# A change to a kernel

A Trainium2 kernel in Tile. Each change is traced through the code before it is run; then its result is given, and at the end why.

## The inputs

From the reference program:

~~~python
kernel_name = 'mk_adj_seq_d2_adj_512_3ed22e'
def setup_inputs(seed: int = 0):
    np.random.seed(seed)
    _w = jnp.asarray
    def _rec_inputs():
        import jax
        import jax.numpy as jnp
        _gk = jax.random.key(seed)
        x = 7.22e-05 + 1 * jax.random.normal(jax.random.fold_in(_gk, 1), (64, 256, 512), jnp.float32)
        _a = jax.random.bernoulli(jax.random.fold_in(_gk, 2), 0.03125, (64, 256, 256))
        _a = jnp.logical_or(_a, jnp.swapaxes(_a, -1, -2))
        _a = jnp.logical_or(_a, jnp.eye(256, dtype=bool))
        _af = _a.astype(jnp.float32)
        adj = _af
        return x, adj
    x, adj = _rec_inputs()
    def _L0_gnn_setup():
        import jax, jax.numpy as jnp
        import numpy as np
        BS, N, H = (8, 2048, 512)
        NEG_INF = -1000000000.0
        LEAKY_SLOPE = 0.01
        key = jax.random.key(seed)
        ks = jax.random.split(key, 8)
        feats = jax.random.normal(ks[0], (BS, N, H), dtype=jnp.float32)
        adj = jax.random.randint(ks[1], (BS, N, N), 0, 2).astype(jnp.float32)
        adj = jnp.maximum(adj, jnp.eye(N, dtype=jnp.float32)[None])
        s = 1.0 / np.sqrt(H)
        return {'feats': feats, 'adj_mat': adj, 'fc_w': jax.random.normal(ks[2], (H, H), dtype=jnp.float32) * s, 'fc_b': jax.random.normal(ks[3], (H,), dtype=jnp.float32) * s, 'q_w': jax.random.normal(ks[4], (1, H), dtype=jnp.float32) * s, 'q_b': jax.random.normal(ks[5], (1,), dtype=jnp.float32) * s, 'k_w': jax.random.normal(ks[6], (1, H), dtype=jnp.float32) * s, 'k_b': jax.random.normal(ks[7], (1,), dtype=jnp.float32) * s}
    _L0_gnn_all = _L0_gnn_setup()
    _L0_gnn_in = {k: v for k, v in _L0_gnn_all.items() if k in ('fc_w', 'fc_b', 'q_w', 'q_b', 'k_w', 'k_b', )}
    del _L0_gnn_all
    def _L1_gnn_setup():
        import jax, jax.numpy as jnp
        import numpy as np
        NUM_HEADS = 8
        EPS = 1e-09
        key = jax.random.key(seed)
        ks = jax.random.split(key, 8)
        B, N, D = (2, 2048, 512)
        s = 1.0 / np.sqrt(D)
        x = jax.random.normal(ks[0], (B, N, D), dtype=jnp.float32)
        adjacency = jax.random.uniform(ks[1], (B, N, N), dtype=jnp.float32)
        W_q = jax.random.normal(ks[2], (D, D), dtype=jnp.float32) * s
        W_k = jax.random.normal(ks[3], (D, D), dtype=jnp.float32) * s
        W_v = jax.random.normal(ks[4], (D, D), dtype=jnp.float32) * s
        b_q = jnp.zeros((D,), jnp.float32)
        b_k = jnp.zeros((D,), jnp.float32)
        b_v = jnp.zeros((D,), jnp.float32)
        w_g = jax.random.normal(ks[5], (2 * D,), dtype=jnp.float32) * (1.0 / np.sqrt(2 * D))
        b_g = jnp.zeros((), jnp.float32)
        return {'x': x, 'adjacency': adjacency, 'W_q': W_q, 'b_q': b_q, 'W_k': W_k, 'b_k': b_k, 'W_v': W_v, 'b_v': b_v, 'w_g': w_g, 'b_g': b_g}
    _L1_gnn_all = _L1_gnn_setup()
    _L1_gnn_in = {k: v for k, v in _L1_gnn_all.items() if k in ('W_q', 'b_q', 'W_k', 'b_k', 'W_v', 'b_v', 'w_g', 'b_g', )}
    del _L1_gnn_all
    return {
        "x": x,
        "adj": adj,
        "L0_gnn_fc_w": _L0_gnn_in["fc_w"],
        "L0_gnn_fc_b": _L0_gnn_in["fc_b"],
        "L0_gnn_q_w": _L0_gnn_in["q_w"],
        "L0_gnn_q_b": _L0_gnn_in["q_b"],
        "L0_gnn_k_w": _L0_gnn_in["k_w"],
        "L0_gnn_k_b": _L0_gnn_in["k_b"],
        "L1_gnn_W_q": _L1_gnn_in["W_q"],
        "L1_gnn_b_q": _L1_gnn_in["b_q"],
        "L1_gnn_W_k": _L1_gnn_in["W_k"],
        "L1_gnn_b_k": _L1_gnn_in["b_k"],
        "L1_gnn_W_v": _L1_gnn_in["W_v"],
        "L1_gnn_b_v": _L1_gnn_in["b_v"],
        "L1_gnn_w_g": _L1_gnn_in["w_g"],
        "L1_gnn_b_g": _L1_gnn_in["b_g"],
    }
~~~

## The kernel

This version passes the check below. Parts that the changes do not touch are left out, as marked.

~~~python
from contextlib import ExitStack
import concourse.bass as bass
import concourse.tile as tile
from concourse import act_sets
from concourse import mybir
from concourse.bass import ts
from concourse.masks import make_identity
from concourse._compat import with_exitstack
F32 = mybir.dt.float32
I32 = mybir.dt.int32
# ... lines 11 to 17 stand in the diff
@with_exitstack
def kernel_body(
    ctx: ExitStack,
    tc: tile.TileContext,
    x: bass.AP,
    adj: bass.AP,
# ... lines 24 to 34 left out
    b_v: bass.AP,
    w_g: bass.AP,
    b_g: bass.AP,
    out: bass.AP,
):
    nc = tc.nc
# ... lines 41 to 47 stand in the diff
    T = GP * TPG
    TOK = GP * N
    NG = NB // GP
    SCALE = 1.0 / HD**0.5
    HALF = D // 2
    xf = x.rearrange("b n d -> (b n) d")
    af = adj.rearrange("b n m -> (b n) m")
    of = out.rearrange("b n d -> (b n) d")
    const = ctx.enter_context(tc.tile_pool(name="const", bufs=1))
    both = [i for i, a in enumerate(act_sets.SETS) if a.name == "natural_log_exp_and_others"]
    nc.scalar.add_instruction(
        mybir.InstLoadActFuncSet(
            name=nc.get_next_instruction_name(), act_func_set_id=both[0], ins=[], outs=[]
        )
    )
    ident = const.tile([P, P], F32, tag="ident", name="ident")
# ... lines 64 to 76 stand in the diff
        t = pool.tile([P, NC, D], F32, tag=tag, name=tag)
        nc.scalar.dma_start(t, src.rearrange("(c p) d -> p c d", p=P))
        return t
    def transposed_weights(w, pool, psum):
        t = pool.tile([P, NC, D], F32, tag="fcT", name="fcT")
        for hc in range(NC):
            pt = psum.tile([P, 512], F32, tag="bank", name=f"pfc_{hc}")
            for oc in range(NC):
                nc.tensor.transpose(pt[:, ts(oc, P)], w[:, oc, ts(hc, P)], ident)
            nc.vector.tensor_copy(t[:, hc, :], pt)
        return t
    wk_row = const.tile([P, D], F32, tag="wk_row", name="wk_row")
# ... lines 89 to 102 stand in the diff
            )
            psc = main.enter_context(
                tc.tile_pool(name="psc", bufs=2, space=bass.MemoryType.PSUM)
            )
            def bank(name):
# ... lines 108 to 130 stand in the diff
            wq_sb = weights(W_q, "wq", wts)
# ... lines 132 to 141 stand in the diff
                for c in range(NC):
                    nc.vector.tensor_copy(w_b[:, c, :], col[:, c : c + 1].to_broadcast([P, P]))
                pw = bank(f"pw_{n}")
                for oc in range(NC):
                    nc.tensor.matmul(
                        pw, lhsT=w_b[:, oc, :], rhs=fc_nat[:, oc, :],
                        start=(oc == 0), stop=(oc == NC - 1),
                    )
                nc.vector.tensor_copy(w_row, pw)
                pk = bank(f"pk_{n}")
                for oc in range(NC):
                    nc.tensor.matmul(
                        pk[:, 0:1], lhsT=w_b[:, oc, :], rhs=fcb_col[:, oc : oc + 1],
# ... lines 155 to 160 stand in the diff
                a11, a12, a21, a22 = (block(w, f, o) for o, f in ((0, 0), (0, 1), (1, 0), (1, 1)))
                s = wts.tile([P, 3, 2, HALF], F32, tag=f"{name}_s", name=f"{name}_s")
                nc.vector.tensor_tensor(s[:, 1], a11, a21, ALU.subtract)
                nc.vector.tensor_tensor(a21, a21, a22, ALU.add)
                nc.vector.tensor_tensor(s[:, 0], a21, a11, ALU.subtract)
                nc.vector.tensor_tensor(s[:, 2], a12, s[:, 0], ALU.subtract)
                return {1: a11, 2: a12, 3: s[:, 2], 4: a22, 5: a21, 6: s[:, 0], 7: s[:, 1]}
# ... lines 168 to 178 stand in the diff
                    self.rows, self.bias = rows, bias
                def add(self, n, dst, start):
                    l, r = (self.b[n], self.a[n]) if self.rows else (self.a[n], self.b[n])
                    for m in range(2):
                        for k in range(2):
                            nc.tensor.matmul(
                                dst[:, m, :], lhsT=l[:, k, ts(m, P)], rhs=r[:, k, :],
                                start=(start and m == 0 and k == 0), stop=(m == 1 and k == 1),
                                skip_group_check=True,
                            )
                def fresh(self, n):
                    dst = bank(f"{self.name}_{n}").rearrange("p (m k) -> p m k", m=2)
                    self.add(n, dst, True)
                    return dst
                def read(self, dst, src, o):
                    if self.bias is None:
                        nc.scalar.copy(dst, src)
                        return
                    for m in range(2):
                        nc.scalar.activation(
                            dst[:, m], src[:, m], AF.Identity,
                            bias=self.bias[:, 2 * o + m : 2 * o + m + 1],
                        )
                def keep(self, src, o, n):
                    s = four.tile([P, 2, HALF], F32, tag="s", name=f"{self.name}_s{n}")
# ... lines 204 to 218 stand in the diff
                def p7(self):
                    self.r2 = self.fresh(7)
# ... lines 221 to 237 stand in the diff
                    super().__init__(name, a, b, out, True)
                    self.to, self.recip = to, r
                def keep(self, src, o, n):
                    k = n // 4
                    s = four.tile([P, 2, HALF], F32, tag="s", name=f"{self.name}_s{n}")
                    for m in range(2):
                        nc.scalar.mul(s[:, m], src[:, m], self.recip[:, TPG * k + m : TPG * k + m + 1])
                    nc.gpsimd.tensor_tensor(s, s, self.out(o, k), ALU.add)
                    return s
                def sum(self, o, k, src, s):
                    dst = self.to(o, k)
                    for m in range(2):
                        nc.vector.scalar_tensor_tensor(
# ... lines 251 to 258 stand in the diff
            a_k = blocks_of_weights(wk_sb, "wk")
            def dot_rows(src, w_row, init, dst, name):
                junk = one.tile([P, D], F32, tag="junk", name=name)
                nc.vector.tensor_tensor_reduce(
                    out=junk, in0=src, in1=w_row, scale=1.0, scalar=init,
                    op0=ALU.mult, op1=ALU.add, accum_out=dst,
                )
# ... lines 266 to 306 stand in the diff
                        nc.tensor.transpose(
# ... lines 308 to 338 stand in the diff
                    nc.vector.reciprocal(
                        recip0[:, self.g, :], pt.rearrange("p (t r) -> p t r", t=T)[:, :, 0]
# ... lines 341 to 346 stand in the diff
                            nc.tensor.matmul(
                                y[:, ts(gr, N)], lhsT=self.x[:, gr * TPG + j, ts(c, P)],
                                rhs=self.e0[:, gr, j, :],
# ... lines 350 to 404 stand in the diff
                        for pr in range(2):
                            for par in range(2):
                                rows = slice(par * HD, (par + 1) * HD)
                                nc.tensor.matmul(
                                    sc[:, par, pr, :],
                                    lhsT=self.kT[rows, 2 * hg + pr, ts(t, P)],
                                    rhs=self.qT[rows, 2 * hg + pr, ts(gr, N)],
                                    start=True,
                                    stop=True,
# ... lines 414 to 527 stand in the diff
        fc_nat = weights(fc_w, "gfc", pool)
        with tc.tile_pool(name="gwps", bufs=2, space=bass.MemoryType.PSUM) as wps:
            fcT = transposed_weights(fc_nat, pool, wps)
        with tc.For_i(0, NG, 1) as g, ExitStack() as stack:
            one = stack.enter_context(tc.tile_pool(name="gone", bufs=1))
            ps = stack.enter_context(
                tc.tile_pool(name="gps", bufs=4, space=bass.MemoryType.PSUM)
            )
            def bank(name):
                return ps.tile([P, 512], F32, tag="gbank", name=name)
# ... lines 538 to 557 left out
            def dots(src, w_row, init, name):
                dst = tile_of([T], name)
                for t in range(T):
                    junk = tile_of([D], "gjunk")
                    nc.vector.tensor_tensor_reduce(
                        out=junk, in0=src[:, t, :], in1=w_row, scale=1.0, scalar=init,
                        op0=ALU.mult, op1=ALU.add, accum_out=dst[:, t : t + 1],
                    )
                return dst
# ... lines 567 to 591 left out
                nc.vector.tensor_tensor(fpg[:, t, :], pf, w["fcb_row"], ALU.add)
# ... lines 593 to 643 left out
                nc.vector.tensor_tensor(v[:, t, :], pp, w["bv_row"], ALU.add)
            og = tile_of([T, D], "gog")
            for t in range(T):
                j0 = (t // TPG) * TPG
                for h in range(NH):
# ... lines 649 to 665 left out
                    for j in range(TPG):
                        nc.tensor.matmul(
                            o[:, 0:HD], lhsT=eT[:, ts(j, P)], rhs=v[:, j0 + j, ts(h, HD)],
                            start=(j == 0), stop=(j == TPG - 1),
                        )
                    nc.vector.scalar_tensor_tensor(
                        og[:, t, ts(h, HD)], o[:, 0:HD], s1, x1[:, t, ts(h, HD)],
                        ALU.mult, ALU.add,
# ... lines 674 to 685 stand in the diff
    "L1_gnn_W_q", "L1_gnn_b_q", "L1_gnn_W_k", "L1_gnn_b_k", "L1_gnn_W_v", "L1_gnn_b_v",
    "L1_gnn_w_g", "L1_gnn_b_g",
# ... lines 688 to 696 left out
    arrays, args = {}, []
# ... lines 698 to 703 left out
    for i, (shape, dtype) in enumerate(_OUTS):
# ... lines 705 to 711 left out
~~~

## The check

Each version is built for the chip and then run in the instruction-level simulator with its race detector on. The run must end, and the outputs must be finite and agree with the reference within bounds. A version can fail by a data race, a semaphore race, a deadlock, NaN or inf, wrong values, a read of memory that it has not written, or a refusal by the build. The simulator fills memory that was never written with NaN and refuses most reads of bytes that still belong to an earlier tile. Tile gives a tile its slot at its first write; tiles of one tag take their slots in the order in which the code first writes them, while other ready work may be reordered; a deadlock over slots is found when the kernel is built.

## Change 1, to the kernel above

~~~diff
--- before.py
+++ after.py
@@ -11,7 +11,7 @@
 AF = mybir.ActivationFunctionType
 ALU = mybir.AluOpType
 AX = mybir.AxisListType
-PE = mybir.EngineType.PE
+ENGINES = {getattr(mybir.EngineType, e) for e in ("PE", "DVE", "Activation", "Pool", "SP")}
 P = 128
 LOWEST = -3.4028234663852886e38
 R_LOW, R_HIGH = 1e-20, 1e25
@@ -41,7 +41,7 @@
     NB, N, D = x.shape
     NH = 8
     HD = D // NH
-    HA = HD + 1
+    RS = P // 4
     NC = D // P
     TPG = N // P
     GP = 2
@@ -64,13 +64,13 @@
     make_identity(nc, ident)
     eps = const.tile([P, 1], F32, tag="eps", name="eps")
     nc.gpsimd.memset(eps, 1e-9)
-    def column(src, tag):
-        t = const.tile([P, NC], F32, tag=tag, name=tag)
+    def column(src, tag, pool=const):
+        t = pool.tile([P, NC], F32, tag=tag, name=tag)
         nc.scalar.dma_start(t, src.rearrange("(c p) -> p c", p=P))
         return t
-    def row(src, tag):
+    def row(src, tag, pool=const):
         n = src.shape[0]
-        t = const.tile([P, n], F32, tag=tag, name=tag)
+        t = pool.tile([P, n], F32, tag=tag, name=tag)
         nc.scalar.dma_start(t, src.unsqueeze(0).to_broadcast([P, n]))
         return t
     def weights(src, tag, pool):
@@ -89,14 +89,13 @@
     wq_row = const.tile([P, D], F32, tag="wq_row", name="wq_row")
     kqc = const.tile([P, 2], F32, tag="kqc", name="kqc")
     recip0 = const.tile([P, NG, T], F32, tag="recip0", name="recip0")
-    recip1 = const.tile([P, NG, T, NH], F32, tag="recip1", name="recip1")
+    recip1 = const.tile([P, NG, 4, 8], F32, tag="recip1", name="recip1")
     def fast():
         main = ExitStack()
         with main:
             one = main.enter_context(tc.tile_pool(name="one", bufs=1))
             wts = main.enter_context(tc.tile_pool(name="wts", bufs=1))
             two = main.enter_context(tc.tile_pool(name="two", bufs=2))
-            three = main.enter_context(tc.tile_pool(name="three", bufs=3))
             four = main.enter_context(tc.tile_pool(name="four", bufs=4))
             ps = main.enter_context(
                 tc.tile_pool(name="ps", bufs=4, space=bass.MemoryType.PSUM)
@@ -108,23 +107,22 @@
                 return ps.tile([P, 512], F32, tag="bank", name=name)
             def pair(name):
                 return psc.tile([P, 2, 512], F32, tag="pair", name=name)
-            def load(g):
+            def load_adj(g):
+                a_sb = one.tile([P, T, N], F32, tag="adj", name=f"adj_{g}")
+                nc.sync.dma_start(a_sb, af[ts(g, TOK), :].rearrange("(t p) m -> p t m", p=P))
+                return a_sb
+            def load_x(g):
                 x_sb = one.tile([P, T, D], F32, tag="x", name=f"x_{g}")
                 nc.sync.dma_start(x_sb, xf[ts(g, TOK), :].rearrange("(t p) d -> p t d", p=P))
-                a_sb = one.tile([P, T, N], F32, tag="adj", name=f"adj_{g}")
-                nc.sync.dma_start(a_sb, af[ts(g, TOK), :].rearrange("(t p) m -> p t m", p=P))
-                return x_sb, a_sb
-            loaded = {0: load(0)}
-            v = const.tile([P, T, NH, HA], F32, tag="v", name="v")
-            nc.gpsimd.memset(v[:, :, :, HD:HA], 1.0)
-            ones = const.tile([P, P // T], F32, tag="ones", name="ones")
+                return x_sb
+            x_0, adj_0 = load_x(0), load_adj(0)
+            ones = const.tile([P, RS], F32, tag="ones", name="ones")
             nc.gpsimd.memset(ones, 1.0)
             fc_nat = one.tile([P, T, D], F32, tag="xT", name="fc_nat")
             nc.scalar.dma_start(fc_nat, fc_w.rearrange("(c p) h -> p c h", p=P))
             kw_col = column(k_w.rearrange("a h -> (a h)"), "kw_col")
             qw_col = column(q_w.rearrange("a h -> (a h)"), "qw_col")
             fcb_col = column(fc_b, "fcb_col")
-            fcb_row = row(fc_b, "fcb_row")
             qb = row(q_b, "qb")
             kb = row(k_b, "kb")
             wv_sb = weights(W_v, "wv", wts)
@@ -132,10 +130,10 @@
             wk_sb = weights(W_k, "wk", wts)
             bq_col = column(b_q, "bq_col")
             bk_col = column(b_k, "bk_col")
-            bv_row = row(b_v, "bv_row")
-            wga_row = row(w_g[0:D], "wga_row")
             wgc_row = row(w_g[D : 2 * D], "wgc_row")
-            bg = row(b_g, "bg")
+            out_row = row(b_v, "out_row")
+            fcb_row = four.tile([P, D], F32, tag="s", name="fcb_row")
+            nc.scalar.dma_start(fcb_row, fc_b.unsqueeze(0).to_broadcast([P, D]))
             fcT = transposed_weights(fc_nat, wts, ps)
             for n, (col, w_row, b) in enumerate(((kw_col, wk_row, kb), (qw_col, wq_row, qb))):
                 w_b = one.tile([P, NC, P], F32, tag="e0", name=f"w_b{n}")
@@ -155,6 +153,25 @@
                         start=(oc == 0), stop=(oc == NC - 1),
                     )
                 nc.vector.tensor_tensor(kqc[:, n : n + 1], pk[:, 0:1], b, ALU.add)
+            for wt, b in ((wq_sb, bq_col), (wk_sb, bk_col)):
+                pb = bank(f"pb_{b.name}")
+                for dc in range(NC):
+                    for c in range(NC):
+                        nc.tensor.matmul(
+                            pb[:, dc : dc + 1], lhsT=wt[:, c, ts(dc, P)], rhs=fcb_col[:, c : c + 1],
+                            start=(c == 0), stop=(c == NC - 1),
+                        )
+                nc.vector.tensor_tensor(b, pb[:, 0:NC], b, ALU.add)
+            f_b = one.tile([P, NC, P], F32, tag="e0", name="f_b")
+            for c in range(NC):
+                nc.vector.tensor_copy(f_b[:, c, :], fcb_col[:, c : c + 1].to_broadcast([P, P]))
+            pb = bank("pb_row")
+            for c in range(NC):
+                nc.tensor.matmul(
+                    pb, lhsT=f_b[:, c, :], rhs=wv_sb[:, c, :], start=(c == 0), stop=(c == NC - 1)
+                )
+            nc.vector.tensor_tensor(out_row, pb, out_row, ALU.add)
+            nc.vector.tensor_tensor(out_row, out_row, fcb_row, ALU.add)
             def block(w, r, c):
                 return w[:, 2 * r : 2 * r + 2, c * HALF : (c + 1) * HALF]
             def blocks_of_weights(w, name):
@@ -168,11 +185,10 @@
             def blocks_of_tokens(xT, name):
                 b11, b12, b21, b22 = (block(xT, f, k) for f, k in ((0, 0), (0, 1), (1, 0), (1, 1)))
                 s = one.tile([P, 4, 2, N], F32, tag="tb", name=name)
-                nc.vector.tensor_tensor(s[:, 0], b12, b11, ALU.subtract)
-                nc.vector.tensor_tensor(s[:, 1], b22, s[:, 0], ALU.subtract)
-                nc.vector.tensor_tensor(s[:, 2], b22, b12, ALU.subtract)
-                nc.vector.tensor_tensor(s[:, 3], b21, s[:, 1], ALU.subtract)
-                return {1: b11, 2: b21, 3: b22, 4: s[:, 3], 5: s[:, 0], 6: s[:, 1], 7: s[:, 2]}
+                sums = ((b12, b11), (b22, s[:, 0]), (b22, b12), (b21, s[:, 1]))
+                def issue(n):
+                    nc.vector.tensor_tensor(s[:, n], *sums[n], ALU.subtract)
+                return {1: b11, 2: b21, 3: b22, 4: s[:, 3], 5: s[:, 0], 6: s[:, 1], 7: s[:, 2]}, issue
             class Product:
                 def __init__(self, name, a, b, out, rows, bias=None):
                     self.name, self.a, self.b, self.out = name, a, b, out
@@ -204,15 +220,14 @@
                     self.read(s, src, o)
                     return s
                 def sum(self, o, k, src, s):
-                    dst = self.out(o, k)
-                    if len(dst.shape) == 4:
-                        src, s = (y.rearrange("p m (h d) -> p m h d", d=HD) for y in (src, s))
-                    nc.vector.tensor_tensor(dst, src, s, ALU.add)
+                    nc.vector.tensor_tensor(self.out(o, k), src, s, ALU.add)
                 def p1(self):
                     self.r = self.fresh(1)
                     self.s1 = self.keep(self.r, 0, 1)
                 def p2(self):
-                    self.sum(0, 0, self.fresh(2), self.s1)
+                    self.r1 = self.fresh(2)
+                def sum_00(self):
+                    self.sum(0, 0, self.r1, self.s1)
                 def p6(self):
                     self.add(6, self.r, False)
                     self.s2 = self.keep(self.r, 1, 2)
@@ -221,17 +236,14 @@
                 def p5(self):
                     self.add(5, self.r, False)
                     self.s4 = self.keep(self.r, 1, 4)
+                def sum_11(self):
                     self.sum(1, 1, self.r2, self.s4)
                 def p3(self):
                     self.add(3, self.r, False)
-                    self.last(0, 1, self.r)
-                def last(self, o, k, src):
-                    dst = self.out(o, k)
-                    if len(dst.shape) == 4:
-                        src = src.rearrange("p m (h d) -> p m h d", d=HD)
-                    self.read(dst, src, o)
+                    self.read(self.out(0, 1), self.r, 0)
                 def p4(self):
                     self.add(4, self.r2, False)
+                def sum_10(self):
                     self.sum(1, 0, self.r2, self.s2)
             class Mixed(Product):
                 def __init__(self, name, a, b, out, to, r):
@@ -251,8 +263,10 @@
                             dst[:, m], src[:, m], self.recip[:, TPG * k + m : TPG * k + m + 1],
                             s[:, m], ALU.mult, ALU.add,
                         )
-                def last(self, o, k, src):
-                    self.sum(o, k, src, self.out(o, k))
+                def p3(self):
+                    self.add(3, self.r, False)
+                def sum_01(self):
+                    self.sum(0, 1, self.r, self.out(0, 1))
             a_fc = blocks_of_weights(fcT, "fc")
             a_v = blocks_of_weights(wv_sb, "wv")
             a_q = blocks_of_weights(wq_sb, "wq")
@@ -266,41 +280,36 @@
             class Group:
                 def __init__(self, g):
                     self.g = g
-                    self.v = v
-                def dots(self):
+                    self.kq = two.tile([P, 2, T], F32, tag="kq", name=f"kq_{g}")
+                def load_adj(self):
+                    self.a = load_adj(self.g)
+                def load_x(self):
+                    self.x = load_x(self.g)
+                def dot(self, t):
+                    for n, w_row in enumerate((wk_row, wq_row)):
+                        dot_rows(
+                            self.x[:, t, :], w_row, kqc[:, n : n + 1],
+                            self.kq[:, n, t : t + 1], f"jkq_{self.g}_{n}_{t}",
+                        )
+                def adjt(self):
                     g = self.g
-                    self.x, self.a = loaded.pop(g)
-                    if g + 1 < NG:
-                        loaded[g + 1] = load(g + 1)
-                    self.kq = two.tile([P, 2, T], F32, tag="kq", name=f"kq_{g}")
-                    for n, w_row in enumerate((wk_row, wq_row)):
-                        for t in range(T):
-                            dot_rows(
-                                self.x[:, t, :], w_row, kqc[:, n : n + 1],
-                                self.kq[:, n, t : t + 1], f"jkq_{g}_{n}_{t}",
-                            )
-                    self.yT = one.tile([P, NC, TOK], F32, tag="xT", name=f"yT_{g}")
                     self.am = two.tile([P, GP, TPG, N], F32, tag="am", name=f"am_{g}")
                     self.e0 = one.tile([P, GP, TPG, N], F32, tag="e0", name=f"e0_{g}")
-                    self.x1 = two.tile([P, T, D], F32, tag="x1", name=f"x1_{g}")
-                    self.c = two.tile([P, T], F32, tag="c", name=f"c_{g}")
-                    self.qT = one.tile([P, NC, TOK], F32, tag="qT", name=f"qT_{g}")
-                    self.kT = one.tile([P, NC, TOK], F32, tag="kT", name=f"kT_{g}")
-                def adjt(self, gr):
-                    pt = bank(f"aTp_{self.g}_{gr}")
-                    for jc in range(TPG):
-                        for ic in range(TPG):
-                            nc.tensor.transpose(
-                                pt[:, jc * N + ic * P : jc * N + (ic + 1) * P],
-                                self.a[:, gr * TPG + ic, ts(jc, P)], ident,
-                            )
-                    nc.vector.tensor_scalar(
-                        self.e0[:, gr].rearrange("p j i -> p (j i)"), pt,
-                        1.0, 1e9, ALU.subtract, ALU.mult,
-                    )
-                    nc.scalar.activation(
-                        self.am[:, gr].rearrange("p j i -> p (j i)"), pt, AF.Identity, bias=eps
-                    )
+                    for gr in range(GP):
+                        pt = bank(f"aTp_{g}_{gr}")
+                        for jc in range(TPG):
+                            for ic in range(TPG):
+                                nc.tensor.transpose(
+                                    pt[:, jc * N + ic * P : jc * N + (ic + 1) * P],
+                                    self.a[:, gr * TPG + ic, ts(jc, P)], ident,
+                                )
+                        nc.vector.tensor_scalar(
+                            self.e0[:, gr].rearrange("p j i -> p (j i)"), pt,
+                            1.0, 1e9, ALU.subtract, ALU.mult,
+                        )
+                        nc.scalar.activation(
+                            self.am[:, gr].rearrange("p j i -> p (j i)"), pt, AF.Identity, bias=eps
+                        )
                 def queries(self):
                     self.qrow = bank(f"qrow_{self.g}")
                     for t in range(T):
@@ -308,31 +317,27 @@
                             self.qrow[:, ts(t, P)], self.kq[:, 1, t : t + 1].to_broadcast([P, P]),
                             ident,
                         )
-                def weights0(self):
-                    pt = self.qrow
-                    for gr in range(GP):
-                        for jc in range(TPG):
-                            t = gr * TPG + jc
-                            nc.vector.scalar_tensor_tensor(
-                                self.e0[:, gr, jc, :], pt[:, ts(gr, N)], self.kq[:, 0, t : t + 1],
-                                self.e0[:, gr, jc, :], ALU.add, ALU.add,
-                            )
-                        e = self.e0[:, gr].rearrange("p j i -> p (j i)")
-                        nc.vector.scalar_tensor_tensor(e, e, 0.01, e, ALU.mult, ALU.max)
-                        nc.scalar.activation(e, e, AF.Exp)
-                def sums0(self):
-                    self.sm0 = bank(f"sm0_{self.g}")[:, 0:P]
+                def weights(self, gr):
+                    for jc in range(TPG):
+                        t = gr * TPG + jc
+                        nc.vector.scalar_tensor_tensor(
+                            self.e0[:, gr, jc, :], self.qrow[:, ts(gr, N)],
+                            self.kq[:, 0, t : t + 1], self.e0[:, gr, jc, :], ALU.add, ALU.add,
+                        )
+                    e = self.e0[:, gr].rearrange("p j i -> p (j i)")
+                    nc.vector.scalar_tensor_tensor(e, e, 0.01, e, ALU.mult, ALU.max)
+                    nc.scalar.activation(e, e, AF.Exp)
+                def sums(self):
+                    sm = bank(f"sm0_{self.g}")[:, 0:P]
                     for jc in range(TPG):
                         for t in range(T):
                             gr, ic = divmod(t, TPG)
                             nc.tensor.matmul(
-                                self.sm0[ts(t, P // T), :], lhsT=ones,
-                                rhs=self.e0[:, gr, jc, ts(ic, P)],
-                                start=(jc == 0), stop=(jc == TPG - 1),
-                                tile_position=(0, t * (P // T)),
+                                sm[ts(t, RS), :], lhsT=ones, rhs=self.e0[:, gr, jc, ts(ic, P)],
+                                start=(jc == 0), stop=(jc == TPG - 1), tile_position=(0, t * RS),
                             )
                     self.sms = one.tile([P, P], F32, tag="sms", name=f"sms_{self.g}")
-                    nc.vector.tensor_copy(self.sms, self.sm0)
+                    nc.scalar.copy(self.sms, sm)
                 def recip(self):
                     pt = bank(f"rc_{self.g}")[:, 0:P]
                     nc.tensor.transpose(pt, self.sms, ident)
@@ -341,6 +346,17 @@
                     )
                 def mix(self, c):
                     g = self.g
+                    if c == 0:
+                        def of_tokens(src):
+                            return lambda o, k: src[
+                                :, TPG * k : TPG * (k + 1), o * HALF : (o + 1) * HALF
+                            ]
+                        self.yT = one.tile([P, NC, TOK], F32, tag="xT", name=f"yT_{g}")
+                        self.x1 = two.tile([P, T, D], F32, tag="x1", name=f"x1_{g}")
+                        b, self.ysum = blocks_of_tokens(self.yT, f"tb_{g}")
+                        self.pf = Mixed(
+                            f"pf_{g}", a_fc, b, of_tokens(self.x), of_tokens(self.x1), recip0[:, g, :]
+                        )
                     y = bank(f"y_{g}_{c}")
                     for gr in range(GP):
                         for j in range(TPG):
@@ -350,55 +366,41 @@
                                 start=(gr == 0 and j == 0), stop=(gr == GP - 1 and j == TPG - 1),
                                 skip_group_check=True,
                             )
-                    if c % 2:
-                        nc.vector.tensor_copy(self.yT[:, c, :], y)
-                    else:
-                        nc.scalar.copy(self.yT[:, c, :], y)
-                    if c == NC - 1:
-                        def of_tokens(src):
-                            return lambda o, k: src[
-                                :, TPG * k : TPG * (k + 1), o * HALF : (o + 1) * HALF
-                            ]
-                        b = blocks_of_tokens(self.yT, f"tb_{g}")
-                        self.f = Mixed(
-                            f"pf_{g}", a_fc, b, of_tokens(self.x), of_tokens(self.x1), recip0[:, g, :]
-                        )
-                        for t in range(T):
-                            nc.gpsimd.tensor_tensor(
-                                self.x[:, t, :], self.x[:, t, :], fcb_row, ALU.add
-                            )
+                    nc.scalar.copy(self.yT[:, c, :], y)
                 def x1t(self, t):
-                    if t == TPG:
-                        self.x1T = one.tile([P, NC, TOK], F32, tag="xT", name=f"x1T_{self.g}")
-                    pt = bank(f"x1Tp_{self.g}_{t}")
+                    g = self.g
+                    if not hasattr(self, "x1T"):
+                        def to(dst):
+                            return lambda o, k: block(dst, o, k)
+                        def to_v(o, k):
+                            return self.v[:, TPG * k : TPG * (k + 1), o * HALF : (o + 1) * HALF]
+                        self.x1T = one.tile([P, NC, TOK], F32, tag="xT", name=f"x1T_{g}")
+                        self.c = two.tile([P, T], F32, tag="c", name=f"c_{g}")
+                        self.qT = one.tile([P, NC, TOK], F32, tag="qT", name=f"qT_{g}")
+                        self.kT = one.tile([P, NC, TOK], F32, tag="kT", name=f"kT_{g}")
+                        self.v = one.tile([P, T, D], F32, tag="v", name=f"v_{g}")
+                        b, self.xsum = blocks_of_tokens(self.x1T, f"t1b_{g}")
+                        self.pv = Product(f"pv_{g}", a_v, b, to_v, True)
+                        self.pq = Product(f"pq_{g}", a_q, b, to(self.qT), False, bq_col)
+                        self.pk = Product(f"pk_{g}", a_k, b, to(self.kT), False, bk_col)
+                    pt = bank(f"x1Tp_{g}_{t}")
                     for c in range(NC):
                         nc.tensor.transpose(pt[:, ts(c, P)], self.x1[:, t, ts(c, P)], ident)
-                    dst = self.x1T[:, :, ts(t, P)]
-                    src = pt.rearrange("p (c k) -> p c k", c=NC)
-                    if t % 2:
-                        nc.scalar.copy(dst, src)
-                    else:
-                        nc.vector.tensor_copy(dst, src)
+                    nc.scalar.copy(
+                        self.x1T[:, :, ts(t, P)], pt.rearrange("p (c k) -> p c k", c=NC)
+                    )
+                def keys(self, t):
                     dot_rows(
                         self.x1[:, t, :], wgc_row, 0.0, self.c[:, t : t + 1], f"jc_{self.g}_{t}"
                     )
-                def projections(self):
-                    def to_v(o, k):
-                        return self.v[:, TPG * k : TPG * (k + 1), 4 * o : 4 * o + 4, 0:HD]
-                    def to(dst):
-                        return lambda o, k: block(dst, o, k)
-                    g = self.g
-                    b = blocks_of_tokens(self.x1T, f"t1b_{g}")
-                    self.pv = Product(f"pv_{g}", a_v, b, to_v, True)
-                    self.pq = Product(f"pq_{g}", a_q, b, to(self.qT), False, bq_col)
-                    self.pk = Product(f"pk_{g}", a_k, b, to(self.kT), False, bk_col)
-                    for t in range(T):
-                        nc.gpsimd.tensor_tensor(
-                            self.x1[:, t, :], self.x1[:, t, :], bv_row, ALU.add
-                        )
+                def residual(self, t):
+                    nc.gpsimd.tensor_tensor(
+                        self.x1[:, t, :], self.x1[:, t, :], out_row, ALU.add
+                    )
                 def scores(self, u):
                     g, (gr, hg) = self.g, divmod(u, 2)
-                    es = []
+                    if u == 0:
+                        self.e, self.esum, self.oTs, self.o = {}, {}, {}, {}
                     for jc in range(TPG):
                         t = gr * TPG + jc
                         sc = pair(f"sc_{g}_{u}_{jc}").rearrange("p a (b i) -> p a b i", b=2)
@@ -414,114 +416,179 @@
                                 )
                         e = four.tile([P, 2, 2, N], F32, tag="e", name=f"e_{g}_{u}_{jc}")
                         nc.scalar.activation(e, sc, AF.Exp, bias=self.c[:, t : t + 1], scale=SCALE)
-                        ef = e.rearrange("p a b i -> p (a b) i")
-                        nc.vector.tensor_tensor(
-                            ef, ef,
-                            self.am[:, gr, jc, :].unsqueeze(1).to_broadcast([P, 4, N]), ALU.mult,
-                        )
-                        es.append(e)
-                    self.es = getattr(self, "es", {})
-                    self.es[u] = es
-                def attend(self, u, ic):
+                        self.e[u, jc] = e
+                def factor(self, u, jc):
+                    ef = self.e[u, jc].rearrange("p a b i -> p (a b) i")
+                    nc.vector.tensor_tensor(
+                        ef, ef,
+                        self.am[:, u // 2, jc, :].unsqueeze(1).to_broadcast([P, 4, N]), ALU.mult,
+                    )
+                def both(self, u):
+                    self.esum[u] = two.tile([P, 2, 2, N], F32, tag="es", name=f"es_{self.g}_{u}")
+                    nc.vector.tensor_tensor(self.esum[u], self.e[u, 0], self.e[u, 1], ALU.add)
+                def attend(self, u):
                     g, (gr, hg) = self.g, divmod(u, 2)
-                    es, t = self.es[u], gr * TPG + ic
-                    o = bank(f"o_{g}_{u}_{ic}")[:, 0 : 4 * HA].rearrange("p (h d) -> p h d", d=HA)
+                    po = pair(f"oT_{g}_{u}")
+                    oT = po[:, 0, :].rearrange("p (r i) -> p r i", r=2)
+                    sm = po[:, 1, 0:N]
+                    for pr in range(2):
+                        for jc in range(TPG):
+                            for par in range(2):
+                                h = 4 * hg + 2 * pr + par
+                                nc.tensor.matmul(
+                                    oT[par * HD : (par + 1) * HD, pr, :],
+                                    lhsT=self.v[:, gr * TPG + jc, ts(h, HD)],
+                                    rhs=self.e[u, jc][:, par, pr, :],
+                                    start=(jc == 0),
+                                    stop=(jc == TPG - 1),
+                                )
                     for h in range(4):
-                        pr, par = divmod(h, 2)
-                        for jc in range(TPG):
-                            nc.tensor.matmul(
-                                o[:, h, :],
-                                lhsT=es[jc][:, par, pr, ts(ic, P)],
-                                rhs=self.v[:, gr * TPG + jc, 4 * hg + h, :],
-                                start=(jc == 0),
-                                stop=(jc == TPG - 1),
+                        nc.tensor.matmul(
+                            sm[ts(h, RS), :], lhsT=ones, rhs=self.esum[u][:, h % 2, h // 2, :],
+                            start=True, stop=True, tile_position=(0, h * RS),
+                        )
+                    self.oTs[u] = two.tile([P, 3, N], F32, tag="oTs", name=f"oTs_{g}_{u}")
+                    nc.scalar.copy(
+                        self.oTs[u].rearrange("p n i -> p (n i)"),
+                        po.rearrange("p a i -> p (a i)")[:, 0 : 3 * N],
+                    )
+                def back(self, u):
+                    self.o[u] = pair(f"o_{self.g}_{u}")
+                    for ic in range(TPG):
+                        for n in range(2):
+                            nc.tensor.transpose(
+                                self.o[u][:, 0, ts(2 * ic + n, P)], self.oTs[u][:, n, ts(ic, P)], ident
                             )
-                    rs = recip1[:, g, t, 4 * hg : 4 * hg + 4]
-                    nc.vector.reciprocal(rs, o[:, :, HD])
-                    if hg == 0:
-                        self.os = getattr(self, "os", {})
-                        self.os[t] = three.tile([P, D], F32, tag="osb", name=f"osb_{g}_{t}")
-                    osb = self.os[t]
-                    half = slice(4 * hg * HD, 4 * (hg + 1) * HD)
+                        nc.tensor.transpose(
+                            self.o[u][:, 1, ts(ic, P)], self.oTs[u][:, 2, ts(ic, P)], ident
+                        )
+                def divide(self, u):
+                    g, (gr, hg) = self.g, divmod(u, 2)
+                    rs = recip1[:, g, u]
+                    nc.vector.reciprocal(
+                        rs, self.o[u][:, 1, 0 : TPG * P].rearrange("p (n r) -> p n r", r=RS)[:, :, 0]
+                    )
+                    osb = four.tile([P, TPG, HALF], F32, tag="osb", name=f"osb_{g}_{u}")
                     nc.vector.tensor_tensor(
-                        osb[:, half].rearrange("p (h d) -> p h d", d=HD),
-                        o[:, :, 0:HD],
-                        rs.unsqueeze(2).to_broadcast([P, 4, HD]),
-                        ALU.mult,
-                    )
-                    if hg == 1:
-                        nc.gpsimd.tensor_tensor(osb, osb, self.x1[:, t, :], ALU.add)
-                        nc.sync.dma_start(of[ts(g * T + t, P), :], osb)
-            def step(a, f):
-                def A(name, *args):
-                    if a is not None:
-                        getattr(a, name)(*args)
-                def F(name, *args):
-                    if f is not None:
-                        getattr(f, name)(*args)
-                def S(which, *ps):
-                    if f is not None:
-                        for p in ps:
-                            getattr(getattr(f, which), p)()
-                F("adjt", 0), F("adjt", 1)
-                F("queries")
-                F("weights0")
-                if a is not None:
-                    a.pk.p3(), a.pk.p4()
-                A("scores", 0)
-                A("scores", 1)
-                A("attend", 0, 0), A("attend", 0, 1)
-                F("sums0")
-                F("mix", 0), F("mix", 1)
-                F("recip")
-                F("mix", 2), F("mix", 3)
-                A("scores", 2)
-                A("attend", 1, 0), A("attend", 1, 1)
-                S("f", "p1", "p2", "p6", "p7", "p5")
-                A("scores", 3)
-                S("f", "p3")
-                A("attend", 2, 0)
-                S("f", "p4")
-                A("attend", 2, 1)
-                F("x1t", 2), F("x1t", 3)
-                F("x1t", 0), F("x1t", 1)
-                F("projections")
-                A("attend", 3, 0), A("attend", 3, 1)
-                S("pv", "p1", "p2", "p6", "p7", "p5")
-                S("pq", "p1")
-                S("pv", "p3", "p4")
-                S("pq", "p2", "p6", "p7", "p5")
-                S("pk", "p1")
-                S("pq", "p3", "p4")
-                S("pk", "p2", "p6", "p7", "p5")
-            with tc.manual_schedule(engines={PE}):
-                groups = {0: Group(0)}
-                groups[0].dots()
-                step(None, groups[0])
+                        osb.rearrange("p t (h d) -> p (t h) d", d=HD),
+                        self.o[u][:, 0, :].rearrange("p (n d) -> p n d", d=HD),
+                        rs.unsqueeze(2).to_broadcast([P, TPG * 4, HD]), ALU.mult,
+                    )
+                    half = slice(hg * HALF, (hg + 1) * HALF)
+                    nc.gpsimd.tensor_tensor(
+                        osb, osb, self.x1[:, gr * TPG : (gr + 1) * TPG, half], ALU.add
+                    )
+                    nc.sync.dma_start(
+                        of[ts(GP * g + gr, N), half].rearrange("(t p) d -> p t d", p=P), osb
+                    )
+            def in_range(lo, hi, name):
+                n0, n1 = (hi - lo) * T, (hi - lo) * T * NH
+                ok = two.tile([P, n0 + n1], F32, tag="es", name=f"ok_{name}")
+                for src, a, b in ((recip0[:, lo:hi].rearrange("p g t -> p (g t)"), 0, n0),
+                                  (recip1[:, lo:hi].rearrange("p g u n -> p (g u n)"), n0, n0 + n1)):
+                    nc.vector.tensor_scalar(ok[:, a:b], src, R_LOW, None, ALU.is_ge)
+                    nc.vector.scalar_tensor_tensor(
+                        ok[:, a:b], src, R_HIGH, ok[:, a:b], ALU.is_le, ALU.mult
+                    )
+                okp = const.tile([P, 1], F32, tag=f"okp_{name}", name=f"okp_{name}")
+                nc.vector.tensor_reduce(okp, ok, AX.X, ALU.min)
+                return okp
+            def step(a, f, n):
+                def of(group):
+                    def issue(pieces):
+                        for piece in pieces.split():
+                            name, *args = piece.split(":")
+                            if group is None:
+                                continue
+                            target = group
+                            if "." in name:
+                                part, name = name.split(".")
+                                target = getattr(group, part)
+                            getattr(target, name)(*map(int, args))
+                    return issue
+                A, F, X = of(a), of(f), of(n)
+                F("adjt")
+                X("load_adj")
+                A("pv.sum_11 scores:0")
+                F("queries weights:0")
+                A("pv.p3")
+                F("weights:1")
+                A("pv.p4 factor:0:0 factor:0:1 pv.sum_10 both:0 scores:2")
+                F("sums")
+                A("attend:0 factor:2:0 factor:2:1 both:2")
+                F("mix:0 mix:1")
+                A("back:0 divide:0")
+                F("ysum:0 recip mix:2 mix:3")
+                A("attend:2")
+                F("ysum:1 ysum:2 ysum:3")
+                F("pf.p1 pf.p2 pf.p6 pf.sum_00")
+                A("scores:1")
+                F("pf.p5 pf.p7")
+                A("factor:1:0 factor:1:1 both:1 back:2 divide:2")
+                F("pf.sum_11 pf.p3 pf.sum_01")
+                A("scores:3 factor:3:0")
+                F("pf.p4 pf.sum_10")
+                A("factor:3:1 both:3")
+                X("load_x")
+                F("x1t:2 x1t:3 x1t:0 x1t:1")
+                A("attend:1")
+                F("xsum:0 xsum:1 xsum:2 xsum:3 keys:2 keys:3 keys:0 keys:1")
+                F("pq.p1 pq.p2 pq.sum_00")
+                A("back:1 divide:1")
+                F("pq.p6 pq.p7")
+                A("attend:3")
+                F("pq.p5 pk.p1 pq.sum_11")
+                X("dot:0")
+                A("back:3 divide:3")
+                F("pq.p3 pq.p4 pq.sum_10")
+                F("residual:0 residual:1 residual:2 residual:3")
+                X("dot:1")
+                F("pk.p2 pk.p6 pk.sum_00 pk.p7 pk.p5 pk.sum_11")
+                X("dot:2")
+                F("pv.p1 pk.p3 pk.p4 pk.sum_10")
+                X("dot:3")
+                F("pv.p2 pv.p6 pv.sum_00 pv.p7 pv.p5")
+            def last_step(a):
+                def A(pieces):
+                    for piece in pieces.split():
+                        name, *args = piece.split(":")
+                        target = a
+                        if "." in name:
+                            part, name = name.split(".")
+                            target = getattr(a, part)
+                        getattr(target, name)(*map(int, args))
+                A("pv.sum_11 scores:0 pv.p3 pv.p4 factor:0:0 factor:0:1 pv.sum_10 both:0")
+                A("scores:2 attend:0 factor:2:0 factor:2:1 both:2 back:0")
+                A("scores:1 divide:0 attend:2 factor:1:0 factor:1:1 both:1 back:2")
+                A("scores:3 divide:2 attend:1 factor:3:0 factor:3:1 both:3 back:1 divide:1")
+                A("attend:3 back:3 divide:3")
+            with tc.manual_schedule(engines=ENGINES):
+                f = Group(0)
+                f.x, f.a = x_0, adj_0
+                for t in range(T):
+                    f.dot(t)
+                a = None
                 for g in range(NG):
-                    if g + 1 < NG:
-                        groups[g + 1] = Group(g + 1)
-                        groups[g + 1].dots()
-                    step(groups[g], groups.get(g + 1))
-                    del groups[g]
-            n0, n1 = NG * T, NG * T * NH
-            ok = one.tile([P, 3, n0 + n1], F32, tag="ok", name="ok")
-            for src, a, b in ((recip0.rearrange("p g t -> p (g t)"), 0, n0),
-                              (recip1.rearrange("p g t h -> p (g t h)"), n0, n0 + n1)):
-                nc.vector.tensor_scalar(ok[:, 0, a:b], src, R_LOW, None, ALU.is_ge)
-                nc.vector.tensor_scalar(ok[:, 1, a:b], src, R_HIGH, None, ALU.is_le)
-            nc.vector.tensor_tensor(ok[:, 2, :], ok[:, 0, :], ok[:, 1, :], ALU.mult)
-            okp = one.tile([P, 1], F32, tag="okp", name="okp")
-            nc.vector.tensor_reduce(okp, ok[:, 2, :], AX.X, ALU.min)
+                    n = Group(g + 1) if g + 1 < NG else None
+                    step(a, f, n)
+                    a, f = f, n
+                    if g == NG - 2:
+                        ok_0 = in_range(0, NG - 4, "0")
+                last_step(a)
+            okp = in_range(NG - 4, NG, "1")
+            nc.vector.tensor_tensor(okp, okp, ok_0, ALU.min)
             pk = bank("pok")
             nc.tensor.transpose(pk[0:1, 0:P], okp, ident)
             oks = one.tile([1, 2], F32, tag="oks", name="oks")
             nc.vector.tensor_reduce(oks[:, 0:1], pk[0:1, 0:P], AX.X, ALU.min)
             nc.vector.tensor_copy(flag, oks[:, 0:1])
-        return dict(
-            fcb_row=fcb_row, bq_col=bq_col, bk_col=bk_col, bv_row=bv_row, wga_row=wga_row, wgc_row=wgc_row, bg=bg,
+    def general(pool):
+        w = dict(
+            fcb_row=row(fc_b, "fcb_row", pool), bv_row=row(b_v, "bv_row", pool),
+            wga_row=row(w_g[0:D], "wga_row", pool), wgc_row=row(w_g[D : 2 * D], "gwgc_row", pool),
+            bg=row(b_g, "bg", pool), bq_col=column(b_q, "gbq_col", pool),
+            bk_col=column(b_k, "gbk_col", pool),
         )
-    def general(w, pool):
         w["wv_sb"] = weights(W_v, "gwv", pool)
         w["wq_sb"] = weights(W_q, "gwq", pool)
         w["wk_sb"] = weights(W_k, "gwk", pool)
@@ -674,12 +741,12 @@
                     )
             nc.sync.dma_start(of[tok, :].rearrange("(t p) d -> p t d", p=P), og)
     flag = const.tile([1, 1], I32, tag="flag", name="flag")
-    w = fast()
+    fast()
     fine = nc.values_load(flag[0:1, 0:1], min_val=0, max_val=1,
                           skip_runtime_bounds_check_because="it is a product of comparisons")
     with tc.If(fine == 0):
         with tc.tile_pool(name="gw", bufs=1) as pool:
-            general(w, pool)
+            general(pool)
 _INS = [
     "x", "adj",
     "L0_gnn_fc_w", "L0_gnn_fc_b", "L0_gnn_q_w", "L0_gnn_q_b", "L0_gnn_k_w", "L0_gnn_k_b",
~~~

### Trace

1. Hunks in order.
- `PE` becomes `ENGINES`: all five engines are scheduled by hand.
- `HA` goes; `RS = 32`.
- `column` and `row` take a pool.
- `recip1` becomes [P, NG, 4, 8]; pool `three` goes.
- `load` splits into `load_adj` and `load_x` (pool `one`); const `v` goes; `ones` is [P, 32].
- `out_row` is new; `fcb_row` moves to `four`, tag "s".
- The fc bias is folded into `bq_col`, `bk_col`, `out_row`: banks `pb_*`, tile `f_b` (tag "e0").
- `blocks_of_tokens` defers its four subtractions (tag "tb").
- `Product` and `Mixed` split off `sum_00`, `sum_11`, `sum_10`, `sum_01`.
- `Group`: new pieces; `v` in `one`; `attend` and `back` use tag "pair"; new tags "es", "oTs" (`two`), "osb" (`four`).
- New `step`, `last_step`, `in_range`.
- `general` loads its own rows into pool `gw`.

2. Sizes. NB=64, N=256, D=512, GP=2 give TPG=2, T=4, TOK=512, NG=32, NC=4, HD=64, HALF=256. `RS` equals the old `P // T` = 32, so `sums` keeps its tile positions 0, 32, 64, 96.

3. Bias fold. x1 now lacks fc_b. `pb[:, dc]` accumulates W[c, dc-block]ᵀ·fcb over c, which is the missing term of q and k. The four groups share a bank one after another. The Trainium skill, "PSUM — Partial Sum Buffer", states that a start matmul clears written-bits, not data, so finished columns survive. `out_row` = fcb·W_v + b_v + fcb. Attention weights sum to one after division, so the v term may be added at the end. `keys` uses x1 without fcb, so c shifts by the same constant fcb·wgc for every key; numerator and `esum` scale alike and it cancels. `residual` follows `keys` and `x1t` in the list, so both read x1 before `out_row` is added.

4. Does tag "s" (4 slots) survive `fcb_row`? It takes one slot and is last read by `tensor_tensor(out_row, out_row, fcb_row, ...)` in setup. In the loop the order is pf s1, s2, s4; pq s1, s2, s4; pk s1, s2; pk s4; pv s1, s2, s4. At `pk.p1` live tiles are pq s2, pq s4, pk s1. At `pv.p5` live tiles are pv s2 and s4. The count never exceeds 4.

5. Tag "bank" (4 slots), middle step.
- Start: pv.r, pv.r2 live. `adjt` adds aTp0, aTp1, whose readers are issued inside `adjt`: 4.
- `queries` reuses an aTp slot. `pv.p3` frees r, `weights:1` frees qrow, `pv.sum_10` frees r2.
- `sums`, `mix`, `recip`: each reader is issued in the same piece.
- pf: r, r1 (`sum_00` frees), r2. `pf.p5` precedes `pf.p7`; p5 touches only r, and `sum_11` follows both.
- pq.r, pq.r2, pk.r: 3 live. After `pq.sum_10`: pk.r, r1, r2. `pv.p1` makes pk.r, pk.r2, pv.r; `pk.sum_10` frees; pv.r1 and pv.r2 follow.
No allocation needs a reader issued later. With pairs, 4 + 2×2 = 8 banks.

6. Tag "pair" (2 slots). sc tiles and `oT` are read in their own piece by ScalarE. `o_u` is freed by `divide`. In `step`, `back:u divide:u` are adjacent. In `last_step`, `back:0`, `scores:1`, `divide:0`: o0 holds one slot, sc_1_0 takes the other, sc_1_1 needs the exp of sc_1_0 or `divide:0`. That exp needs an "e" slot, checked next. `divide:0` on VectorE depends only on o0.

7. Tag "e" (4 slots). `scores:0` and `scores:2` fill four. `scores:1` comes after `attend:0` (and `attend:2` in `step`). In `last_step` `scores:1` reuses the two of unit 0, freed by `attend:0` earlier on PE; `scores:3` follows `attend:2`. In `step`, `scores:3` joins unit 1: four live. "es" (2): 0, 2, then 1 after `attend:0`, 3 after `attend:2`. "oTs": freed by `back` before the second next `attend`. Every slot comes free from earlier work.

8. Single-slot tags.
- "adj": `load_adj` follows `adjt` of the previous tile.
- "x": `load_x` follows `pf.sum_10`, the last reader of x; the `dot` pieces come later.
- "xT": yT is last read by `pf.p2` and `ysum:3`; x1T written later, last read by `pv.p2`, before the next `mix`.
- "tb": t1b is read by `pv.p3` (s[:,2]) and `pv.p4` (s[:,3]) in the next step, both ahead of `ysum:0`.
- "qT": written at `pq.sum_00`, after `scores:3` of the older group. "kT" likewise.
- "v": first written at `pv.sum_00`, after `attend:3`.
- "e0": `f_b` is read in setup; e0 is last read by `mix:3`.
- x1 (2 slots): x1_a is read until `divide:3`, x1_f written in the same step.

9. Are v blocks written before use? `attend:0` (gr 0, heads 0–3) reads block (0,0), from `pv.sum_00`. `attend:2` (gr 1, columns 0–255) reads (0,1), from `pv.p3`. `attend:1` reads (1,0), from `pv.sum_10`; `attend:3` reads (1,1), from `pv.sum_11`. All come earlier. `ysum:0` reads yT chunks 0–1 only, written by `mix:0 mix:1`. `pf.sum_10` completes x1 before `x1t`.

10. `attend` layout. par=0 writes partitions 0–63 and par=1 partitions 64–127 of one bank, so interleaved groups are in different quadrants. pr=1 starts after pr=0 finished. K=128 everywhere, so these are column tiles, not row tiles. `sm` fills all 128 partitions of bank 1, columns 0–255, with h%2=par, h//2=pr. The copy reads columns 0–767: all written. It spans two banks, as the passing exp of `sc` does; the skill page "Advanced Engine Details and Errata" says trn2 allows multi-bank reads.

11. `back` and `divide`. Bank 0 slot 2·ic+n holds heads 2n, 2n+1, so index n = ic·4+h over 64 columns, matching `(t h)`. Bank 1 columns ic·128+h·32 give rs[ic·4+h], 8 values. Each VectorE op has one PSUM tensor input. The GpSimd add touches SBUF only. The store covers batch 2g+gr, half hg; four units cover everything once.

12. `in_range`. At g=30, step(29, 30, 31) has finished recip1 up to group 29; range 0..28 is written. Size 28·36 = 1008 floats fits the 1024 of "es"; esum tiles are free after `attend:3`. The second call covers 28..32 after `last_step`.

13. SBUF per partition, KiB. const: ident 0.5, wk/wq/wgc/out rows 8, recip0 0.5, recip1 4, small tiles under 1: about 14. one: adj 4, x 8, xT 8, e0 4, tb 8, junk 2, sms 0.5, qT 8, kT 8, v 8: 58.5. wts: 4×8 + 4×6 = 56. two: 2×(am 4, x1 8, es 4, oTs 3) = 38 plus small. four: 4×(s 2, e 4, osb 2) = 32. Total about 199, some 9 under the 208 usable by the skill page on SBUF. `gw` gains about 8 after `main` closes; other tiles of `general` are left out. The definition of `manual_schedule` is left out.

14. Weighing. No slot cycle, unwritten read or indexing error was found. The riskiest new access is `ysum:0` waiting for the slot of "tb" while `pv.p3`/`pv.p4` of the older group still need it; `A("pv.p4 ...")` stands before `F("ysum:0 ...")` and closes it. Residual risk lies in space and in hand ordering of all engines. The forecast is a pass.

Verdict before the run: it passes the check (chance of passing: 77 in 100).

### Result

The version passed the check. It also gave the right result on a Trainium2 chip.

## Why change 1 passed

A near version deadlocked:

~~~text
DeadlockException: Deadlock detected!
Tile ok_0_15672 (needed by I-15673, InstTensorScalarPtr from kernel.py::489) is waiting for a slot of tag 'tb' of pool 'one' (bufs=1); all of that tag's slots are held by t1b_30_15441.
Tile qrow_31_15710 (needed by I-15711, InstMatmult from kernel.py::316) is waiting for a slot of tag 'bank' of pool 'ps' (bufs=4); all of that tag's slots are held by aTp_31_0_15681, aTp_31_1_15688, pv_30_1_15627, pv_30_7_15661.
If the tiles on a line above must be live at the same time, raise bufs= for their tag or give some of them another tag.
  line 774, in kernel: with _tile.TileContext(nc) as tc:
~~~

From that version to this one:

~~~diff
--- before.py
+++ after.py
@@ -484,5 +484,5 @@
             def in_range(lo, hi, name):
                 n0, n1 = (hi - lo) * T, (hi - lo) * T * NH
-                ok = one.tile([P, n0 + n1], F32, tag="tb", name=f"ok_{name}")
+                ok = two.tile([P, n0 + n1], F32, tag="es", name=f"ok_{name}")
                 for src, a, b in ((recip0[:, lo:hi].rearrange("p g t -> p (g t)"), 0, n0),
                                   (recip1[:, lo:hi].rearrange("p g u n -> p (g u n)"), n0, n0 + n1)):
@@ -574,7 +574,7 @@
                     a, f = f, n
                     if g == NG - 2:
-                        ok_0 = in_range(0, NG - 2, "0")
+                        ok_0 = in_range(0, NG - 4, "0")
                 last_step(a)
-            okp = in_range(NG - 2, NG, "1")
+            okp = in_range(NG - 4, NG, "1")
             nc.vector.tensor_tensor(okp, okp, ok_0, ALU.min)
             pk = bank("pok")
~~~

The weakest place was the slot for `ok` in `in_range`, issued between `step(29, 30, 31)` and `step(30, 31, None)` under `manual_schedule(engines=ENGINES)`. The rule behind the message: when all of a tag's slots are held, a tile gets a slot only when a holder is released, and a slot wait whose release itself waits for work behind it in the engine order is a deadlock.

The line `ok = two.tile([P, n0 + n1], F32, tag="es", ...)` keeps it right. Each esum tile is last read by `attend`, and `attend:3` has already been issued, so no later instruction holds "es".

The near version used tag 'tb' (bufs=1), held by t1b_30_15441, whose last reader, `pv.p4` of group 30 (it reads `s[:, 3]`), is issued only in the next step. VectorE stops at `ok_0`, so the `tensor_scalar` readers of aTp_31_0 and aTp_31_1 do not run. With pv_30_1 and pv_30_7 all four banks are held, and qrow_31 waits. `F("queries weights:0")` precedes `pv.p4` on PE, which closes the cycle. The message names no reader; this chain comes from the code. The build gave no program.

`NG - 4` gives 28·36 = 1008 floats, inside the 1024 of "es". `NG - 2` gives 1080 and would enlarge both slots (not run).

The trace in hindsight. The forecast was right. Step 12 decided it: "esum tiles are free after `attend:3`" and 1008 against 1024; step 8 noted that t1b lives into the next step.

Step 8 names wrong readers. `blocks_of_tokens` returns `3: b22`, a block of the "xT" tile, so `pv.p3` does not read t1b; only `pv.p4` does in the next step, and step 14 repeats the error. For the same reason yT is last read by `pf.p3` and x1T by `pv.p3` in the next step, not by `p2`. The last reader of x is `pf.sum_01`, not `pf.sum_10`, which reads s2. The conclusions stand: `pf.p3` precedes `x1t`, `pv.p3` precedes `mix:0`, `pv.p4` precedes `ysum:0`, and `pf.sum_01` precedes `load_x`.

Step 14 ranked `ysum:0` above the `ok` slot. Step 13 rested on left-out lines for `general` and `manual_schedule`. The pass settles the space and ordering doubts; the chip run confirms the values.

To carry over. When a scratch tile borrows a pool tag inside a hand-ordered pipeline, check that fewer than `bufs` of the tiles holding that tag's slots have their last reader issued after the scratch tile's first write, including tiles carried into the next step.
